# A change to a kernel

A Trainium2 kernel in raw Bass. Each change is traced through the code before it is run; then its result is given, and at the end why.

## The kernel

This version passes the check below.

~~~python
import concourse.bass as bass
from concourse import mybir
from contextlib import ExitStack
P = 128
LOOKUPS = 8
def dlrm_tower(nc, ids, dense, tables, w1, b1, w2, b2, w3, out):
    fp32 = mybir.dt.float32
    fp32r = mybir.dt.float32r
    fp16 = mybir.dt.float16
    i32 = mybir.dt.int32
    ALU = mybir.AluOpType
    ACT = mybir.ActivationFunctionType
    batch, n_tables = ids.shape
    depth = dense.shape[1]
    assert depth == P
    tiles = batch // P
    feats = n_tables + 1
    hid1, hid2 = w2.shape
    n1, n2 = hid1 // P, hid2 // P
    QUAD = 32
    QUADS = P // QUAD
    cols = feats - 1
    share = [cols // QUADS + (q < cols % QUADS) for q in range(QUADS)]
    first = [sum(share[:q]) for q in range(QUADS)]
    n_z = max(share)
    z_rows = [QUAD * sum(s > c for s in share) for c in range(n_z)]
    pair_row = [i * (2 * feats - i - 1) // 2 for i in range(cols + 1)]
    n_pairs = feats * cols // 2
    sizes = [table.shape[0] for table in tables]
    looked = sorted(sorted(range(n_tables), key=lambda f: sizes[f])[:LOOKUPS])
    assert max(sizes[f] for f in looked) <= 2048
    whole = [sizes[f] // P for f in looked]
    rest = [sizes[f] % P for f in looked]
    assert all(rest)
    chunks = [w + 1 for w in whole]
    max_chunks = max(chunks)
    widths = sorted(set(whole))
    RING = 8
    gathered = [f for f in range(n_tables) if f not in looked]
    PER = 4
    order = [n_tables] + gathered
    lots = [order[k:k + PER] for k in range(0, len(order), PER)]
    n_lots = len(lots)
    HALF = 16
    HALVES = QUAD // HALF
    assert HALF * cols <= 512
    ctx = ExitStack()
    with ctx:
        def sb(name, shape, dt=fp32):
            return ctx.enter_context(nc.sbuf_tensor(name, shape, dt))
        def pb(name, shape):
            return ctx.enter_context(nc.psum_tensor(name, shape, fp32))
        def sem(name):
            return ctx.enter_context(nc.semaphore(name))
        idx = sb("idx", [P, tiles, n_tables], i32)
        ids16 = sb("ids16", [P, tiles, n_tables], fp16)
        ident16 = sb("ident16", [P, P], fp16)
        table_rows = sb("table_rows", [P, 2, max_chunks, depth])
        table_hi = sb("table_hi", [P, 2, max_chunks, depth], fp32r)
        table_lo = sb("table_lo", [P, 2, max_chunks, depth], fp32r)
        row_of = [sb(f"row_of_{w}", [P, w + 1]) for w in widths]
        id_rows = sb("id_rows", [P, 2, batch])
        hot = sb("hot", [P, RING, batch], fp32r)
        rows = sb("rows", [P, tiles, len(order), depth])
        ident = sb("ident", [P, P])
        zero = sb("zero", [P, 1])
        T = sb("T", [P, batch, QUAD])
        Z = sb("Z", [P, n_z, batch])
        W1z = sb("W1z", [P, n_z, hid1])
        W1x = sb("W1x", [P, hid1])
        W2 = sb("W2", [P, n1, hid2])
        n_small = n1 + n2 + n2
        small_rows = sb("small_rows", [n_small, P])
        small = sb("small", [P, n_small])
        B1 = small[:, 0:n1]
        B2 = small[:, n1:n1 + n2]
        W3 = small[:, n1 + n2:n_small]
        H1 = sb("H1", [P, n1, P])
        H2 = sb("H2", [P, n2, P])
        y = sb("y", [1, batch])
        pT = [pb(f"pT{i}", [P, PER * P]) for i in range(2)]
        pZ = [pb(f"pZ{i}", [P, HALVES, 512]) for i in range(2)]
        pH1 = pb("pH1", [P, n1, P])
        pH2 = pb("pH2", [P, n2 + 1, P])
        pY = pH2[0:1, n2, :]
        idx_in = sem("idx_in")
        dense_in = sem("dense_in")
        table_in = [sem(f"table_in_{i}") for i in range(2)]
        ids16_made = sem("ids16_made")
        ids_spread = sem("ids_spread")
        ids_kept = sem("ids_kept")
        hi_made = sem("hi_made")
        lo_made = sem("lo_made")
        hot_made = sem("hot_made")
        hot_used = sem("hot_used")
        looked_kept = sem("looked_kept")
        small_in = sem("small_in")
        small_turned = sem("small_turned")
        small_kept = sem("small_kept")
        w1_in = sem("w1_in")
        w2_in = sem("w2_in")
        rows_in = [[sem(f"rows_in_{t}_{m}") for m in range(n_lots)] for t in range(tiles)]
        ident_set = sem("ident_set")
        ident16_set = sem("ident16_set")
        row_of_set = sem("row_of_set")
        zero_set = sem("zero_set")
        pads_zero = sem("pads_zero")
        w1_zero = sem("w1_zero")
        lot_turned = sem("lot_turned")
        lot_kept_v = sem("lot_kept_v")
        lot_kept_a = sem("lot_kept_a")
        products = sem("products")
        spread_v = sem("spread_v")
        spread_a = sem("spread_a")
        h1_sum = sem("h1_sum")
        h1_kept = sem("h1_kept")
        h2_sum = sem("h2_sum")
        h2_kept = sem("h2_kept")
        y_sum = sem("y_sum")
        y_kept = sem("y_kept")
        y_out = sem("y_out")
        def lot_number(t, m):
            return t * n_lots + m
        def by_act(t, m):
            return t == 0 or m % 2 == 1
        def wait_lot_kept(eng, t, m):
            before = [(u, k) for u in range(t + 1) for k in range(n_lots) if (u, k) <= (t, m)]
            count = sum(by_act(u, k) == by_act(t, m) for u, k in before)
            eng.wait_ge(lot_kept_a if by_act(t, m) else lot_kept_v, count)
        def lot_copies(t, m):
            lot = lots[m]
            starts = [s for s, f in enumerate(lot) if s == 0 or f != lot[s - 1] + 1]
            for s0, s1 in zip(starts, starts[1:] + [len(lot)]):
                src = pT[lot_number(t, m) % 2][:, s0 * P:s1 * P].rearrange("d (f b) -> d f b", f=s1 - s0)
                dst = T[:, t * P:(t + 1) * P, lot[s0]:lot[s0] + s1 - s0].rearrange("d b f -> d f b")
                yield dst, src
        def spread_views(t, h, j, q):
            i0, k = first[q], share[q]
            src = pZ[t % 2][QUAD * j:QUAD * (j + 1), h, 0:HALF * cols]
            src = src.rearrange("g (s i) -> g s i", i=cols)[:, :, i0:i0 + k]
            b0 = t * P + QUAD * j + HALF * h
            return Z[QUAD * q:QUAD * (q + 1), 0:k, b0:b0 + HALF].rearrange("g i s -> g s i"), src
        LOT_LAG = 2
        LOTS_A = range(0, n_lots - 2)
        LOTS_B = range(n_lots - 2, n_lots)
        SPREADS_V = [(j, q) for j in range(0, QUADS // 2) for q in range(QUADS)]
        SPREADS_A = [(j, q) for j in range(QUADS // 2, QUADS) for q in range(QUADS)]
        block = ctx.enter_context(nc.Block())
        @block.sync
        def _(sp):
            sp.dma_start(idx[:, :, :], ids.rearrange("(t p) f -> p t f", p=P)).then_inc(idx_in, 16)
            def load_table(k):
                if k >= 2:
                    sp.wait_ge(hi_made, k - 1)
                    sp.wait_ge(lo_made, k - 1)
                table, w, n = tables[looked[k]], whole[k], whole[k] * P
                sp.dma_start(table_rows[:, k % 2, 0:w, :],
                             table[0:n, :].rearrange("(p c) d -> p c d", c=w)).then_inc(table_in[k % 2], 16)
                sp.dma_start(table_rows[0:rest[k], k % 2, w, :],
                             table[n:n + rest[k], :]).then_inc(table_in[k % 2], 16)
            def load_w1(i):
                q = max(q for q in range(QUADS) if first[q] <= i)
                sp.dma_start(W1z[QUAD * q + i + 1:QUAD * q + feats, i - first[q], :],
                             w1[pair_row[i]:pair_row[i + 1], :]).then_inc(w1_in, 16)
            load_table(0)
            load_table(1)
            sp.dma_start(rows[:, :, 0, :], dense.rearrange("(t p) d -> p t d", p=P)).then_inc(dense_in, 16)
            sp.wait_ge(w1_zero, 1)
            w1_lot = -(-cols // (LOOKUPS - 1))
            for k in range(1, LOOKUPS):
                for i in range(w1_lot * (k - 1), min(w1_lot * k, cols)):
                    load_w1(i)
                if k + 1 < LOOKUPS:
                    load_table(k + 1)
            sp.wait_ge(y_kept, tiles)
            sp.dma_start(out.rearrange("b o -> o b"), y[:, :]).then_inc(y_out, 16)
            sp.wait_ge(y_out, 16)
        @block.gpsimd
        def _(pool):
            nc.gpsimd.memset(ident[:, :], 0.0).then_inc(ident_set, 1)
            pool.wait_ge(ident_set, 1)
            nc.gpsimd.affine_select(out=ident[:, :], in_=ident[:, :], compare_op=ALU.not_equal, fill=1.0,
                                    base=0, pattern=[[-1, P]], channel_multiplier=1).then_inc(ident_set, 1)
            for tile_, w in zip(row_of, widths):
                nc.gpsimd.iota(tile_[:, 0:w], pattern=[[1, w]], base=0, channel_multiplier=w,
                               allow_small_or_imprecise_dtypes=True).then_inc(row_of_set, 1)
                nc.gpsimd.iota(tile_[:, w:w + 1], pattern=[[1, 1]], base=w * P, channel_multiplier=1,
                               allow_small_or_imprecise_dtypes=True).then_inc(row_of_set, 1)
            pool.wait_ge(idx_in, 16)
            for t in range(tiles):
                for m in range(n_lots):
                    for f in lots[m]:
                        if f < n_tables:
                            pool.indirect_dma_start(
                                out=rows[:, t, order.index(f), :], out_offset=None, in_=tables[f],
                                in_offset=bass.IndirectOffsetOnAxis(ap=idx[:, t, f:f + 1], axis=0),
                            ).then_inc(rows_in[t][m], 16)
        @block.vector
        def _(dve):
            nc.vector.memset(zero[:, :], 0.0).then_inc(zero_set, 1)
            dve.wait_ge(idx_in, 16)
            nc.vector.tensor_copy(ids16[:, :, :], idx[:, :, :]).then_inc(ids16_made, 1)
            dve.wait_ge(ident_set, 2)
            nc.vector.tensor_copy(ident16[:, :], ident[:, :]).then_inc(ident16_set, 1)
            def make_lo(k):
                dve.wait_ge(hi_made, k + 1)
                w, part = whole[k], k % 2
                nc.vector.tensor_tensor(table_lo[:, part, 0:w, :], table_rows[:, part, 0:w, :],
                                        table_hi[:, part, 0:w, :], ALU.subtract)
                nc.vector.tensor_tensor(table_lo[0:rest[k], part, w, :], table_rows[0:rest[k], part, w, :],
                                        table_hi[0:rest[k], part, w, :], ALU.subtract).then_inc(lo_made, 1)
            def make_hot(k):
                dve.wait_ge(ids_kept, k + 1)
                if k == 0:
                    dve.wait_ge(row_of_set, 2 * len(widths))
                of = row_of[widths.index(whole[k])]
                for c in range(chunks[k]):
                    n = sum(chunks[:k]) + c
                    if n >= RING:
                        dve.wait_ge(hot_used, n - RING + 1)
                    nc.vector.tensor_scalar(hot[:, n % RING, :], id_rows[:, k % 2, :], of[:, c:c + 1], None,
                                            ALU.is_equal).then_inc(hot_made, 1)
            def keep_lot(t, m):
                if not by_act(t, m):
                    dve.wait_ge(lot_turned, lot_number(t, m) + 1)
                    for to, of in lot_copies(t, m):
                        last = nc.vector.tensor_copy(to, of)
                    last.then_inc(lot_kept_v, 1)
            def spread(t):
                for h in range(HALVES):
                    dve.wait_ge(products, HALVES * t + h + 1)
                    for j, q in SPREADS_V:
                        last = nc.vector.tensor_copy(*spread_views(t, h, j, q))
                    last.then_inc(spread_v, 1)
            def relu2(t):
                dve.wait_ge(h2_sum, t + 1)
                for n in range(n2):
                    last = nc.vector.tensor_scalar(H2[:, n, :], pH2[:, n, :], B2[:, n:n + 1], 0.0,
                                                   ALU.add, ALU.max)
                last.then_inc(h2_kept, 1)
            def keep_y(t):
                dve.wait_ge(y_sum, t + 1)
                nc.vector.tensor_copy(y[:, t * P:(t + 1) * P], pY).then_inc(y_kept, 1)
            for k in range(LOOKUPS):
                make_lo(k)
                make_hot(k)
                if k == 1:
                    dve.wait_ge(small_turned, 1)
                    nc.vector.tensor_copy(small[:, :], pH2[:, 0, 0:n_small]).then_inc(small_kept, 1)
            spread(0)
            for t in range(tiles):
                if t > 0:
                    relu2(t - 1)
                if t + 1 < tiles:
                    for m in range(n_lots):
                        keep_lot(t + 1, m)
                if t > 0:
                    keep_y(t - 1)
                if t + 1 < tiles:
                    spread(t + 1)
            relu2(tiles - 1)
            keep_y(tiles - 1)
        @block.scalar
        def _(act):
            act.dma_start(small_rows[0:n1, :], b1.rearrange("(c p) -> c p", p=P)).then_inc(small_in, 16)
            act.dma_start(small_rows[n1:n1 + n2, :], b2.rearrange("(c p) -> c p", p=P)).then_inc(small_in, 16)
            act.dma_start(small_rows[n1 + n2:n_small, :],
                          w3.rearrange("(c p) o -> c (p o)", p=P)).then_inc(small_in, 16)
            act.dma_start(W1x[:, :], w1[n_pairs:n_pairs + depth, :]).then_inc(w2_in, 16)
            act.dma_start(W2[:, :, :], w2.rearrange("(c p) n -> p c n", p=P)).then_inc(w2_in, 16)
            def keep_ids(k):
                act.wait_ge(ids_spread, k + 1)
                if k >= 2:
                    act.wait_ge(hot_made, sum(chunks[:k - 1]))
                nc.scalar.copy(id_rows[:, k % 2, :], pZ[1][:, k % 2, :]).then_inc(ids_kept, 1)
            def make_hi(k):
                act.wait_ge(table_in[k % 2], 32 * (k // 2 + 1))
                if k >= 2:
                    act.wait_ge(hot_used, sum(chunks[:k - 1]))
                w, part = whole[k], k % 2
                nc.scalar.copy(table_hi[:, part, 0:w, :], table_rows[:, part, 0:w, :])
                nc.scalar.copy(table_hi[0:rest[k], part, w, :],
                               table_rows[0:rest[k], part, w, :]).then_inc(hi_made, 1)
            def keep_looked(k):
                act.wait_ge(hot_used, sum(chunks[:k + 1]))
                nc.scalar.copy(T[:, :, looked[k]], pZ[0][:, k % 2, :]).then_inc(looked_kept, 1)
            def keep_lot(t, m):
                if by_act(t, m):
                    act.wait_ge(lot_turned, lot_number(t, m) + 1)
                    for to, of in lot_copies(t, m):
                        last = nc.scalar.copy(to, of)
                    last.then_inc(lot_kept_a, 1)
            def spread(t):
                for h in range(HALVES):
                    act.wait_ge(products, HALVES * t + h + 1)
                    for j, q in SPREADS_A:
                        last = nc.scalar.copy(*spread_views(t, h, j, q))
                    last.then_inc(spread_a, 1)
            def relu1(t):
                act.wait_ge(h1_sum, t + 1)
                if t == 0:
                    act.wait_ge(small_kept, 1)
                for n in range(n1):
                    last = nc.scalar.activation(H1[:, n, :], pH1[:, n, :], ACT.Relu, bias=B1[:, n:n + 1])
                last.then_inc(h1_kept, 1)
            make_hi(0)
            keep_ids(0)
            make_hi(1)
            keep_ids(1)
            act.wait_ge(zero_set, 1)
            nc.scalar.copy(W1z[:, :, :].rearrange("p c n -> p (c n)"),
                           zero[:, :].broadcast_to((P, n_z * hid1))).then_inc(w1_zero, 1)
            for k in range(LOOKUPS):
                if 1 <= k < LOOKUPS - 1:
                    keep_ids(k + 1)
                    make_hi(k + 1)
                if k == LOOKUPS - 1:
                    nc.scalar.copy(T[:, :, feats:QUAD],
                                   zero[:, :].unsqueeze(2).broadcast_to((P, batch, QUAD - feats))).then_inc(pads_zero, 1)
                if 0 <= k - LOT_LAG < n_lots:
                    keep_lot(0, k - LOT_LAG)
                keep_looked(k)
            for m in range(LOOKUPS - LOT_LAG, n_lots):
                keep_lot(0, m)
            spread(0)
            for t in range(tiles):
                if t + 1 < tiles:
                    for m in range(n_lots):
                        keep_lot(t + 1, m)
                relu1(t)
                if t + 1 < tiles:
                    spread(t + 1)
        @block.tensor
        def _(pe):
            def turn_small():
                pe.wait_ge(ident_set, 2)
                pe.wait_ge(small_in, 48)
                nc.tensor.transpose(pH2[:, 0, 0:n_small], small_rows[:, :],
                                    ident[0:n_small, 0:n_small]).then_inc(small_turned, 1)
            def spread_ids(k):
                if k == 0:
                    pe.wait_ge(ids16_made, 1)
                    pe.wait_ge(ident16_set, 1)
                if k >= 2:
                    pe.wait_ge(ids_kept, k - 1)
                f = looked[k]
                for t in range(tiles):
                    last = nc.tensor.matmul(pZ[1][:, k % 2, t * P:(t + 1) * P],
                                            ids16[:, t, f:f + 1].broadcast_to((P, P)), ident16[:, :],
                                            start=True, stop=True)
                last.then_inc(ids_spread, 1)
            def look_up(k):
                if k >= 2:
                    pe.wait_ge(looked_kept, k - 1)
                pe.wait_ge(lo_made, k + 1)
                for c in range(chunks[k]):
                    n = sum(chunks[:k]) + c
                    r = P if c < whole[k] else rest[k]
                    pe.wait_ge(hot_made, n + 1)
                    nc.tensor.matmul(pZ[0][:, k % 2, :], table_hi[0:r, k % 2, c, :], hot[0:r, n % RING, :],
                                     start=c == 0, stop=False)
                    nc.tensor.matmul(pZ[0][:, k % 2, :], table_lo[0:r, k % 2, c, :], hot[0:r, n % RING, :],
                                     start=False, stop=c == whole[k]).then_inc(hot_used, 1)
            def turn_lot(t, m):
                n = lot_number(t, m)
                if n >= 2:
                    wait_lot_kept(pe, (n - 2) // n_lots, (n - 2) % n_lots)
                if n_tables in lots[m] and t == 0:
                    pe.wait_ge(ident_set, 2)
                    pe.wait_ge(dense_in, 16)
                pe.wait_ge(rows_in[t][m], 16 * sum(f < n_tables for f in lots[m]))
                for s, f in enumerate(lots[m]):
                    last = nc.tensor.transpose(pT[n % 2][:, s * P:(s + 1) * P],
                                               rows[:, t, order.index(f), :], ident[:, :])
                last.then_inc(lot_turned, 1)
            def interact(t):
                if t == 0:
                    pe.wait_ge(pads_zero, 1)
                    pe.wait_ge(looked_kept, LOOKUPS)
                if t >= 2:
                    pe.wait_ge(spread_v, HALVES * (t - 1))
                    pe.wait_ge(spread_a, HALVES * (t - 1))
                wait_lot_kept(pe, t, n_lots - 2)
                wait_lot_kept(pe, t, n_lots - 1)
                for s in range(QUAD):
                    for j in range(QUADS):
                        b = t * P + QUAD * j + s
                        c0 = (s % HALF) * cols
                        last = nc.tensor.matmul(
                            pZ[t % 2][QUAD * j:QUAD * (j + 1), s // HALF, c0:c0 + cols],
                            T[:, b, :], T[:, b, 0:cols], start=True, stop=True)
                    if s % HALF == HALF - 1:
                        last.then_inc(products, 1)
            def layer1(t, units):
                if units[0] == 0:
                    if t == 0:
                        pe.wait_ge(w1_in, 16 * cols)
                        pe.wait_ge(w2_in, 32)
                    else:
                        pe.wait_ge(h1_kept, t)
                    pe.wait_ge(spread_v, HALVES * (t + 1))
                    pe.wait_ge(spread_a, HALVES * (t + 1))
                bs = slice(t * P, (t + 1) * P)
                for n in units:
                    ns = slice(n * P, (n + 1) * P)
                    nc.tensor.matmul(pH1[:, n, :], W1x[:, ns], T[:, bs, feats - 1], start=True, stop=False)
                    for c in range(n_z):
                        k = z_rows[c]
                        last = nc.tensor.matmul(pH1[:, n, :], W1z[0:k, c, ns], Z[0:k, c, bs],
                                                start=False, stop=c == n_z - 1)
                if units[-1] == n1 - 1:
                    last.then_inc(h1_sum, 1)
            def layer2(t):
                pe.wait_ge(h1_kept, t + 1)
                if t == 0:
                    pe.wait_ge(small_kept, 1)
                else:
                    pe.wait_ge(y_kept, t)
                for n in range(n2):
                    for c in range(n1):
                        last = nc.tensor.matmul(pH2[:, n, :], W2[:, c, n * P:(n + 1) * P], H1[:, c, :],
                                                start=c == 0, stop=c == n1 - 1)
                last.then_inc(h2_sum, 1)
            def layer3(t):
                pe.wait_ge(h2_kept, t + 1)
                for c in range(n2):
                    last = nc.tensor.matmul(pY, W3[:, c:c + 1], H2[:, c, :], start=c == 0, stop=c == n2 - 1)
                last.then_inc(y_sum, 1)
            spread_ids(0)
            turn_small()
            for k in range(LOOKUPS):
                if k + 1 < LOOKUPS:
                    spread_ids(k + 1)
                look_up(k)
                if 0 <= k - LOT_LAG < n_lots:
                    turn_lot(0, k - LOT_LAG)
            for m in range(LOOKUPS - LOT_LAG, n_lots):
                turn_lot(0, m)
            interact(0)
            for t in range(tiles):
                if t > 0:
                    layer2(t - 1)
                if t + 1 < tiles:
                    for m in LOTS_A:
                        turn_lot(t + 1, m)
                layer1(t, range(0, n1 - 1))
                if t + 1 < tiles:
                    for m in LOTS_B:
                        turn_lot(t + 1, m)
                layer1(t, range(n1 - 1, n1))
                if t > 0:
                    layer3(t - 1)
                if t + 1 < tiles:
                    interact(t + 1)
            layer2(tiles - 1)
            layer3(tiles - 1)
def kernel(**inputs):
    import numpy as np
    import concourse.bacc as bacc
    from concourse import mybir as mb
    from concourse.bass_utils import run_bass_kernel_spmd
    nc = bacc.Bacc("TRN2", target_bir_lowering=False, num_devices=1)
    arrays, aps = {}, {}
    for name, value in inputs.items():
        a = np.ascontiguousarray(value)
        arrays[f"in_{name}"] = a
        aps[name] = nc.dram_tensor(f"in_{name}", a.shape, mb.dt.from_np(a.dtype), kind="ExternalInput").ap()
    batch, n_tables = inputs["ids"].shape
    out = nc.dram_tensor("out", (batch, 1), mb.dt.float32, kind="ExternalOutput").ap()
    dlrm_tower(nc, aps["ids"], aps["r_dense_x"], [aps[f"tbl_{f}"] for f in range(n_tables)],
               aps["W_top1"], aps["b_top1"], aps["W_top2"], aps["b_top2"], aps["W_top3"], out)
    result = run_bass_kernel_spmd(nc, [arrays], core_ids=[0])
    return result.results[0]["out"]
~~~

## The check

Each version is built for the chip and then run in the instruction-level simulator with its race detector on. The run must end, and the outputs must be finite and agree with the reference within bounds. A version can fail by a data race, a semaphore race, a deadlock, NaN or inf, wrong values, a read of memory that it has not written, or a refusal by the build. The simulator fills memory that was never written with NaN and refuses most reads of bytes that still belong to an earlier tile. The race detector takes semaphore waits and drains, with what follows from them, as order. Queue order serves between TensorE's matmuls and transposes, except in the row-tile case below; on another engine it does not order a compute instruction's write after an earlier compute instruction's read, whatever the distance. It also counts as data races, when nothing orders them, two engines on one PSUM bank and 32-partition quadrant, reads included; two matmuls from different row tiles of one tiling mode into one bank and quadrant; and two Pool instructions in which different Q7 cores both read or both write the same 16 partitions, the cores being counted from each operand's start partition. A wait on an engine's compute instruction covers its earlier compute instructions. Most reads of SBUF or PSUM bytes last written under another tensor's name are refused, padding included.

## Change 1, to the kernel above

~~~diff
--- before.py
+++ after.py
@@ -2,7 +2,7 @@
 from concourse import mybir
 from contextlib import ExitStack
 P = 128
-LOOKUPS = 8
+LOOKUPS = 7
 def dlrm_tower(nc, ids, dense, tables, w1, b1, w2, b2, w3, out):
     fp32 = mybir.dt.float32
     fp32r = mybir.dt.float32r
@@ -36,6 +36,8 @@
     max_chunks = max(chunks)
     widths = sorted(set(whole))
     RING = 8
+    PARTS = 3
+    last_chunk = [sum(chunks[:k + 1]) - 1 for k in range(LOOKUPS)]
     gathered = [f for f in range(n_tables) if f not in looked]
     PER = 4
     order = [n_tables] + gathered
@@ -56,9 +58,12 @@
         ids16 = sb("ids16", [P, tiles, n_tables], fp16)
         ident16 = sb("ident16", [P, P], fp16)
         table_rows = sb("table_rows", [P, 2, max_chunks, depth])
-        table_hi = sb("table_hi", [P, 2, max_chunks, depth], fp32r)
-        table_lo = sb("table_lo", [P, 2, max_chunks, depth], fp32r)
-        row_of = [sb(f"row_of_{w}", [P, w + 1]) for w in widths]
+        table_hi = sb("table_hi", [P, PARTS, max_chunks, depth], fp32r)
+        table_lo = sb("table_lo", [P, PARTS, max_chunks, depth], fp32r)
+        row_of = [sb(f"row_of_{w}", [P, w]) for w in widths]
+        minus_row = [sb(f"minus_row_{w}", [P, 1]) for w in widths]
+        square = sb("square", [P, batch])
+        one = sb("one", [P, 1])
         id_rows = sb("id_rows", [P, 2, batch])
         hot = sb("hot", [P, RING, batch], fp32r)
         rows = sb("rows", [P, tiles, len(order), depth])
@@ -92,6 +97,9 @@
         hi_made = sem("hi_made")
         lo_made = sem("lo_made")
         hot_made = sem("hot_made")
+        squared = sem("squared")
+        rest_hot_made = sem("rest_hot_made")
+        one_set = sem("one_set")
         hot_used = sem("hot_used")
         looked_kept = sem("looked_kept")
         small_in = sem("small_in")
@@ -145,33 +153,32 @@
         LOTS_B = range(n_lots - 2, n_lots)
         SPREADS_V = [(j, q) for j in range(0, QUADS // 2) for q in range(QUADS)]
         SPREADS_A = [(j, q) for j in range(QUADS // 2, QUADS) for q in range(QUADS)]
+        def load_table(k, queue):
+            if k >= 2:
+                queue.wait_ge(hi_made, k - 1)
+                queue.wait_ge(lo_made, k - 1)
+            table, w, n = tables[looked[k]], whole[k], whole[k] * P
+            queue.dma_start(table_rows[:, k % 2, 0:w, :],
+                            table[0:n, :].rearrange("(p c) d -> p c d", c=w)).then_inc(table_in[k % 2], 16)
+            queue.dma_start(table_rows[0:rest[k], k % 2, w, :],
+                            table[n:n + rest[k], :]).then_inc(table_in[k % 2], 16)
         block = ctx.enter_context(nc.Block())
         @block.sync
         def _(sp):
             sp.dma_start(idx[:, :, :], ids.rearrange("(t p) f -> p t f", p=P)).then_inc(idx_in, 16)
-            def load_table(k):
-                if k >= 2:
-                    sp.wait_ge(hi_made, k - 1)
-                    sp.wait_ge(lo_made, k - 1)
-                table, w, n = tables[looked[k]], whole[k], whole[k] * P
-                sp.dma_start(table_rows[:, k % 2, 0:w, :],
-                             table[0:n, :].rearrange("(p c) d -> p c d", c=w)).then_inc(table_in[k % 2], 16)
-                sp.dma_start(table_rows[0:rest[k], k % 2, w, :],
-                             table[n:n + rest[k], :]).then_inc(table_in[k % 2], 16)
             def load_w1(i):
                 q = max(q for q in range(QUADS) if first[q] <= i)
                 sp.dma_start(W1z[QUAD * q + i + 1:QUAD * q + feats, i - first[q], :],
                              w1[pair_row[i]:pair_row[i + 1], :]).then_inc(w1_in, 16)
-            load_table(0)
-            load_table(1)
+            load_table(1, sp)
             sp.dma_start(rows[:, :, 0, :], dense.rearrange("(t p) d -> p t d", p=P)).then_inc(dense_in, 16)
-            sp.wait_ge(w1_zero, 1)
-            w1_lot = -(-cols // (LOOKUPS - 1))
-            for k in range(1, LOOKUPS):
-                for i in range(w1_lot * (k - 1), min(w1_lot * k, cols)):
+            w1_lot = -(-cols // (LOOKUPS - 2))
+            for k in range(2, LOOKUPS):
+                load_table(k, sp)
+                if k == 2:
+                    sp.wait_ge(w1_zero, 1)
+                for i in range(w1_lot * (k - 2), min(w1_lot * (k - 1), cols)):
                     load_w1(i)
-                if k + 1 < LOOKUPS:
-                    load_table(k + 1)
             sp.wait_ge(y_kept, tiles)
             sp.dma_start(out.rearrange("b o -> o b"), y[:, :]).then_inc(y_out, 16)
             sp.wait_ge(y_out, 16)
@@ -181,10 +188,10 @@
             pool.wait_ge(ident_set, 1)
             nc.gpsimd.affine_select(out=ident[:, :], in_=ident[:, :], compare_op=ALU.not_equal, fill=1.0,
                                     base=0, pattern=[[-1, P]], channel_multiplier=1).then_inc(ident_set, 1)
-            for tile_, w in zip(row_of, widths):
-                nc.gpsimd.iota(tile_[:, 0:w], pattern=[[1, w]], base=0, channel_multiplier=w,
+            for w, of, minus in zip(widths, row_of, minus_row):
+                nc.gpsimd.iota(of[:, :], pattern=[[1, w]], base=0, channel_multiplier=w,
                                allow_small_or_imprecise_dtypes=True).then_inc(row_of_set, 1)
-                nc.gpsimd.iota(tile_[:, w:w + 1], pattern=[[1, 1]], base=w * P, channel_multiplier=1,
+                nc.gpsimd.iota(minus[:, :], pattern=[[1, 1]], base=-w * P, channel_multiplier=-1,
                                allow_small_or_imprecise_dtypes=True).then_inc(row_of_set, 1)
             pool.wait_ge(idx_in, 16)
             for t in range(tiles):
@@ -198,23 +205,26 @@
         @block.vector
         def _(dve):
             nc.vector.memset(zero[:, :], 0.0).then_inc(zero_set, 1)
+            nc.vector.memset(one[:, :], 1.0).then_inc(one_set, 1)
             dve.wait_ge(idx_in, 16)
             nc.vector.tensor_copy(ids16[:, :, :], idx[:, :, :]).then_inc(ids16_made, 1)
             dve.wait_ge(ident_set, 2)
             nc.vector.tensor_copy(ident16[:, :], ident[:, :]).then_inc(ident16_set, 1)
             def make_lo(k):
                 dve.wait_ge(hi_made, k + 1)
-                w, part = whole[k], k % 2
-                nc.vector.tensor_tensor(table_lo[:, part, 0:w, :], table_rows[:, part, 0:w, :],
-                                        table_hi[:, part, 0:w, :], ALU.subtract)
-                nc.vector.tensor_tensor(table_lo[0:rest[k], part, w, :], table_rows[0:rest[k], part, w, :],
-                                        table_hi[0:rest[k], part, w, :], ALU.subtract).then_inc(lo_made, 1)
+                if k >= PARTS:
+                    dve.wait_ge(hot_used, last_chunk[k - PARTS] + 1)
+                w, whole_rows, rest_rows = whole[k], table_rows[:, k % 2], table_rows[0:rest[k], k % 2]
+                hi, lo = table_hi[:, k % PARTS], table_lo[:, k % PARTS]
+                nc.vector.tensor_tensor(lo[:, 0:w, :], whole_rows[:, 0:w, :], hi[:, 0:w, :], ALU.subtract)
+                nc.vector.tensor_tensor(lo[0:rest[k], w, :], rest_rows[:, w, :], hi[0:rest[k], w, :],
+                                        ALU.subtract).then_inc(lo_made, 1)
             def make_hot(k):
                 dve.wait_ge(ids_kept, k + 1)
                 if k == 0:
                     dve.wait_ge(row_of_set, 2 * len(widths))
                 of = row_of[widths.index(whole[k])]
-                for c in range(chunks[k]):
+                for c in range(whole[k]):
                     n = sum(chunks[:k]) + c
                     if n >= RING:
                         dve.wait_ge(hot_used, n - RING + 1)
@@ -262,6 +272,7 @@
             keep_y(tiles - 1)
         @block.scalar
         def _(act):
+            load_table(0, act)
             act.dma_start(small_rows[0:n1, :], b1.rearrange("(c p) -> c p", p=P)).then_inc(small_in, 16)
             act.dma_start(small_rows[n1:n1 + n2, :], b2.rearrange("(c p) -> c p", p=P)).then_inc(small_in, 16)
             act.dma_start(small_rows[n1 + n2:n_small, :],
@@ -271,18 +282,30 @@
             def keep_ids(k):
                 act.wait_ge(ids_spread, k + 1)
                 if k >= 2:
-                    act.wait_ge(hot_made, sum(chunks[:k - 1]))
+                    act.wait_ge(hot_made, sum(whole[:k - 1]))
                 nc.scalar.copy(id_rows[:, k % 2, :], pZ[1][:, k % 2, :]).then_inc(ids_kept, 1)
             def make_hi(k):
                 act.wait_ge(table_in[k % 2], 32 * (k // 2 + 1))
-                if k >= 2:
-                    act.wait_ge(hot_used, sum(chunks[:k - 1]))
-                w, part = whole[k], k % 2
-                nc.scalar.copy(table_hi[:, part, 0:w, :], table_rows[:, part, 0:w, :])
-                nc.scalar.copy(table_hi[0:rest[k], part, w, :],
-                               table_rows[0:rest[k], part, w, :]).then_inc(hi_made, 1)
+                if k >= PARTS:
+                    act.wait_ge(hot_used, last_chunk[k - PARTS] + 1)
+                w = whole[k]
+                nc.scalar.copy(table_hi[:, k % PARTS, 0:w, :], table_rows[:, k % 2, 0:w, :])
+                nc.scalar.copy(table_hi[0:rest[k], k % PARTS, w, :],
+                               table_rows[0:rest[k], k % 2, w, :]).then_inc(hi_made, 1)
+            def make_rest_hot(k):
+                if k == 0:
+                    act.wait_ge(row_of_set, 2 * len(widths))
+                    act.wait_ge(one_set, 1)
+                nc.scalar.activation(square[:, :], id_rows[:, k % 2, :], ACT.Square,
+                                     bias=minus_row[widths.index(whole[k])][:, :]).then_inc(squared, 1)
+                n = last_chunk[k]
+                if n >= RING:
+                    act.wait_ge(hot_used, n - RING + 1)
+                act.wait_ge(squared, k + 1)
+                nc.scalar.activation(hot[:, n % RING, :], square[:, :], ACT.Relu,
+                                     bias=one[:, :], scale=-2.0).then_inc(rest_hot_made, 1)
             def keep_looked(k):
-                act.wait_ge(hot_used, sum(chunks[:k + 1]))
+                act.wait_ge(hot_used, last_chunk[k] + 1)
                 nc.scalar.copy(T[:, :, looked[k]], pZ[0][:, k % 2, :]).then_inc(looked_kept, 1)
             def keep_lot(t, m):
                 if by_act(t, m):
@@ -303,23 +326,26 @@
                 for n in range(n1):
                     last = nc.scalar.activation(H1[:, n, :], pH1[:, n, :], ACT.Relu, bias=B1[:, n:n + 1])
                 last.then_inc(h1_kept, 1)
+            act.wait_ge(zero_set, 1)
+            nc.scalar.copy(T[:, :, feats:QUAD],
+                           zero[:, :].unsqueeze(2).broadcast_to((P, batch, QUAD - feats))).then_inc(pads_zero, 1)
             make_hi(0)
             keep_ids(0)
             make_hi(1)
             keep_ids(1)
-            act.wait_ge(zero_set, 1)
+            make_rest_hot(0)
             nc.scalar.copy(W1z[:, :, :].rearrange("p c n -> p (c n)"),
                            zero[:, :].broadcast_to((P, n_z * hid1))).then_inc(w1_zero, 1)
             for k in range(LOOKUPS):
-                if 1 <= k < LOOKUPS - 1:
-                    keep_ids(k + 1)
-                    make_hi(k + 1)
-                if k == LOOKUPS - 1:
-                    nc.scalar.copy(T[:, :, feats:QUAD],
-                                   zero[:, :].unsqueeze(2).broadcast_to((P, batch, QUAD - feats))).then_inc(pads_zero, 1)
+                if k + 2 < LOOKUPS:
+                    make_hi(k + 2)
+                keep_looked(k)
+                if k + 1 < LOOKUPS:
+                    make_rest_hot(k + 1)
+                if k + 2 < LOOKUPS:
+                    keep_ids(k + 2)
                 if 0 <= k - LOT_LAG < n_lots:
                     keep_lot(0, k - LOT_LAG)
-                keep_looked(k)
             for m in range(LOOKUPS - LOT_LAG, n_lots):
                 keep_lot(0, m)
             spread(0)
@@ -356,10 +382,13 @@
                 for c in range(chunks[k]):
                     n = sum(chunks[:k]) + c
                     r = P if c < whole[k] else rest[k]
-                    pe.wait_ge(hot_made, n + 1)
-                    nc.tensor.matmul(pZ[0][:, k % 2, :], table_hi[0:r, k % 2, c, :], hot[0:r, n % RING, :],
+                    if c < whole[k]:
+                        pe.wait_ge(hot_made, sum(whole[:k]) + c + 1)
+                    else:
+                        pe.wait_ge(rest_hot_made, k + 1)
+                    nc.tensor.matmul(pZ[0][:, k % 2, :], table_hi[0:r, k % PARTS, c, :], hot[0:r, n % RING, :],
                                      start=c == 0, stop=False)
-                    nc.tensor.matmul(pZ[0][:, k % 2, :], table_lo[0:r, k % 2, c, :], hot[0:r, n % RING, :],
+                    nc.tensor.matmul(pZ[0][:, k % 2, :], table_lo[0:r, k % PARTS, c, :], hot[0:r, n % RING, :],
                                      start=False, stop=c == whole[k]).then_inc(hot_used, 1)
             def turn_lot(t, m):
                 n = lot_number(t, m)
~~~

### Trace

1. The hunks, in order.
 - `LOOKUPS` goes from 8 to 7; `looked`, `order`, `lots` and `max_chunks` follow it.
 - `PARTS = 3` and `last_chunk` are new.
 - `table_hi` and `table_lo` take three parts; `row_of_w` becomes `[P, w]`; `minus_row_w`, `square`, `one` are new.
 - Semaphores `squared`, `rest_hot_made`, `one_set` are new.
 - `load_table(k, queue)` moves out; table 0 goes on ACT's queue, the rest on SP's; the W1 loads are regrouped.
 - Pool's second iota writes `minus_row`.
 - DVE sets `one`; `make_lo` uses `k % PARTS`; `make_hot` makes only the whole chunks.
 - ACT gains `make_rest_hot`; `make_hi`, `keep_ids`, `keep_looked` get new counts; the pad copy moves forward; the loop is reordered.
 - PE waits on `hot_made` or `rest_hot_made` by chunk.

2. Values of the rest chunk. `minus_row` is `-w*P - p`, so `Square` gives `(id - row)^2`, and `Relu` with `scale=-2.0`, bias 1 gives 1 at zero and 0 from 1 upwards. Ids of looked tables stay below 2048, so fp16 and fp32 hold them exactly. Only rows `0:r` of the hot tile reach PE. `one` is written by DVE under `one_set`, and `minus_row` under `row_of_set`, whose total is still `2 * len(widths)`; ACT waits on both at k=0. The values agree.

3. Table parts. For k=3, `make_hi` reuses part 0 after `hot_used >= last_chunk[0] + 1`; PE had waited `lo_made >= 1` before those matmuls, so the DVE read of `table_hi` is ordered too. `make_lo(3)` has the same wait. `table_rows` slot 0 is refilled by `load_table(2)` after `hi_made >= 1` and `lo_made >= 1`. `table_in[0]` takes ACT's two DMAs to 32 first; `hi_made >= 1` follows the wait for 32, so the increments to 64 come later. No mixed count there.

4. Hot ring. Chunk n goes to slot n % 8 from either engine after `hot_used >= n - 7`, thus after PE read chunk n-8. PE reads a whole chunk at `sum(whole[:k]) + c + 1` and a rest chunk at `k + 1`; DVE's count advances only for whole chunks, so both numbers match.

5. Can the waits form a cycle? First trip: `make_rest_hot(0)` may wait for `hot_used` if table 0 has more than eight chunks, but PE needs only `spread_ids(1)`, `lo_made` 1 and DVE's whole chunks. Middle trip k=3: `make_hi(5)` needs `load_table(5)`, which waits for `hi_made` 4 and `lo_made` 4; `make_hi(3)` was issued at k=1, and the rest chunks of tables up to 3 were issued by trip 2. `keep_looked(3)` needs that same rest chunk. `keep_ids(5)` needs `spread_ids(5)`, which PE issues after `look_up(3)` and `turn_lot(0, 1)`, and `ids_kept` 4. Last trip k=6 only runs `keep_looked` and `keep_lot`. SP's `w1_zero` wait follows `load_table(2)`, and ACT's copy needs no table 2. No cycle appears.

6. `square` has one slot. Does `Square(k+1)` overwrite it while `Relu(k)` may still read? Between them stands `keep_looked(k)`: `hot_used >= last_chunk[k] + 1` follows PE's wait for `rest_hot_made >= k + 1`, raised by that Relu. The reuse is ordered. Within a trip, `act.wait_ge(squared, k + 1)` orders Relu after Square.

7. `id_rows` overwrite. `keep_ids(2)` writes slot 0 after `hot_made >= sum(whole[:1])`, which covers DVE; ACT's own read by `Square(0)` is covered by the `squared >= 1` wait. This direction is ordered.

8. `id_rows` in the other direction: who orders `Square(k)` after `keep_ids(k)`? Formerly DVE alone read it, behind `dve.wait_ge(ids_kept, k + 1)`. Now ACT reads `id_rows[:, k % 2, :]`, and `make_rest_hot` has no wait on `ids_kept`.
 k=0: ACT issues `keep_ids(0)`, `make_hi(1)`, `keep_ids(1)`, `Square(0)`. The intervening waits are `table_in[1] >= 32`, from SP's loads, and `ids_spread >= 2`, from `spread_ids(1)`, which waits on no `ids_kept`. On its first pass `row_of_set` and `one_set` do not depend on ACT. Nothing returns to ACT from `ids_kept`.
 k=1: `keep_looked(0)` brings `rest_hot_made >= 1`, raised by `Relu(0)`, issued after `keep_ids(1)`; that one is ordered.
 k=2: `keep_ids(2)` is issued after `make_rest_hot(1)`. `keep_looked(1)` brings `rest_hot_made` 2, from the earlier `Relu(1)`, and DVE's `ids_kept >= 2`; `spread_ids(2)` asked for `ids_kept` 1. `make_hi(3)` rests on `hi_made` and `lo_made` 2, from earlier work. None reaches `keep_ids(2)`. k=3 to 6 repeat this.
 Only ACT's queue stands between write and read. The Trainium skill's page "VectorE: DVE Perf Modes" reports same-engine read-after-write read stale without a semaphore, a ScalarE accumulator used as `scale` included, though it also says one intervening DVE op removes that case. Here other copies intervene, but the check takes waits and drains as order and, between compute instructions, grants queue order to TensorE alone.

9. The remaining places. The pad copy waits for `zero_set` and writes columns of `T` no one else writes; `interact(0)` keeps `pads_zero` and `looked_kept` 7. PSUM use of `pZ[0]`, `pZ[1]` keeps its waits. `hot` as fp32r is written by ACT as `table_hi` already is. Space: two more parts of `max_chunks * 512` bytes, `square` at `batch * 4` and one more `rows` column; the table sizes are not printed, so no total can be formed.

10. Weighing. Values, counts and progress hold. The one access left without semaphore order is ACT's read of `id_rows` in `Square` after ACT's own copy, on every schedule for k=0 and 2 to 6. The forecast is a reported data race there; the doubt is whether the detector lets a distant read after a write on one queue stand.

Verdict before the run: it fails with a data race (chance of passing: 38 in 100).

### Result

The version failed with a data race.

~~~text
RaceCondition: Single-core race (core 0)
READ(id_rows) without proper synchronization with prior op WRITE(id_rows) which is Activation instruction #11, but this READ is only synchronized with Activation instructions through #0.
Prior Instruction I-609 : ACT TensorCopy wait:S[ids_spread]>=1 out=[dt.float32@id_rows_set:[[1024, 128], [1, 512]]] in=[dt.float32@pZ1_set:[[1024, 128], [1, 512]]]  update:S[ids_kept]++1
Current Instruction I-617 : ACT Activation wait:S[one_set]>=1 out=[dt.float32@square_set:[[512, 128], [1, 512]]] in=[dt.float32@id_rows_set:[[1024, 128], [1, 512]], dt.float32@minus_row_7_set:[[1, 128], [1, 1]], 1, 0] func=ActivationFunctionType.Square  update:S[squared]++1
~~~

## Trying a fix

Step 8 found this fault. I-609 is `keep_ids(0)` writing `id_rows`, Activation instruction #11; I-617 is the `Square` of `make_rest_hot(0)`, synchronized only through #0. The repair is a wait on `ids_kept` for `k + 1` before every `Square`, which also covers the later tables.

~~~diff
--- before.py
+++ after.py
@@ -294,4 +294,5 @@
                                table_rows[0:rest[k], k % 2, w, :]).then_inc(hi_made, 1)
             def make_rest_hot(k):
+                act.wait_ge(ids_kept, k + 1)
                 if k == 0:
                     act.wait_ge(row_of_set, 2 * len(widths))
~~~

`keep_ids(k)` raises `ids_kept` to `k + 1` on completion, so the new wait orders its write before `Square(k)`. That copy is always issued earlier on ACT: before the loop for tables 0 and 1, one trip earlier for the rest. No new cycle or space arises. The remaining risk is a second fault in the ring, the table parts or the values of the rest chunk, hidden so far; steps 2 to 7 hold on rereading. Chance of passing: 90 in 100.

The patched version passed the check.

The run confirms that the wait removes the reported race and that no other fault stops the version; it was not run on a chip. The patch cures the fault. For k=1 the wait adds nothing, since step 8 already found order there; skipping it for k=1 was not tried. What it gives up is any overlap of `Square(k)` with an unfinished `keep_ids(k)`. The same wait could stand in ACT's program just before each `make_rest_hot` call.

## Why change 1 failed

The deciding rule is the check's: waits and drains, with what follows from them, are order, and among compute instructions queue order serves only between TensorE's matmuls and transposes, except in the row-tile case. Before the change only DVE read `id_rows`, behind `dve.wait_ge(ids_kept, k + 1)`; ACT's new read came without it.

On a chip (not run) harm is unsettled. The Trainium skill's VectorE page measures stale same-engine reads after a write, but between consecutive ops, and one intervening DVE op removed them. Here several ACT copies intervene.

The trace in hindsight. The forecast was right, and step 8 decided it. Recounted: step 5's counts for `make_hi(5)` and `spread_ids(5)` hold, and so do step 7's `sum(whole[:1])` and step 8's order for k=1. Step 1 lists `keep_looked` among the new counts, but `last_chunk[k] + 1` is the old `sum(chunks[:k + 1])` respelled. Step 8's finding for k=2 to 6 follows from the code but has no run of its own.

The result settles step 10's doubt: a read several instructions after the write on ACT's queue is still refused. `minus_row_7` gives eight chunks for table 0, so step 5's possible `hot_used` wait does not arise. The total of step 9 is still not printed, but the patched version builds, so the space suffices.

To carry over. When a buffer's reader moves to, or is added on, the engine that writes it, check that a wait or a drain, or what follows from one, orders the new read after the write, as it did for k=1; the old reader's own wait does not pass to the new one, and other instructions between write and read on that queue give no order in this check.
